# A change to a kernel

A Trainium2 kernel in raw Bass for eight cores. Each change is traced through the code before it is run; then its result is given, and at the end why.

## The inputs

The reference program's inputs, by name, type and shape, before any split over the cores:

~~~text
x: float32 [128, 32, 512]
itok_B_0_15: int32 [128]
itok_B_3_7: int32 [128]
itok_B_2_6: int32 [128]
itok_B_0_7: int32 [128]
itok_B_2182_4065: int32 [128]
_lenS: int32 [128]
L0_cond_weights: float32 [16, 32, 32]
L1_cond_A: float32 [8, 512, 16]
L1_cond_B: float32 [8, 16, 512]
L2_cond_W_gate: float32 [1376, 512]
L2_cond_W_up: float32 [1376, 512]
L2_cond_W_down: float32 [512, 1376]
L2_cond_A_gate: float32 [1, 16, 16, 512]
L2_cond_B_gate: float32 [1, 16, 1376, 16]
L2_cond_A_up: float32 [1, 16, 16, 512]
L2_cond_B_up: float32 [1, 16, 1376, 16]
L2_cond_A_down: float32 [1, 16, 16, 1376]
L2_cond_B_down: float32 [1, 16, 512, 16]
L3_cond_W_sess: float32 [8, 32, 64]
L3_cond_b_sess: float32 [8, 64]
L3_cond_W2: float32 [64, 32]
L3_cond_b2: float32 [32]
~~~

## The kernel

This version passes the check below. Parts that the changes do not touch are left out, as marked.

~~~python
import numpy as np
import concourse.bass as bass
import concourse.mybir as mybir
F32, R32, I32 = mybir.dt.float32, mybir.dt.float32r, mybir.dt.int32
ALU, ACT = mybir.AluOpType, mybir.ActivationFunctionType
CORES = 8
BATCH, CH, T = 128, 32, 512
P = 128
NB = BATCH // CORES
NT = NB * CH
G = NT // P
GB = P // CH
Q = 2
QB = NB // Q
QT = NT // Q
KH = T // P
F = 1376
FC = -(-F // P)
RK = 16
NA0, NA1, NA2, NS = 16, 8, 16, 8
HID, SRC = 64, 32
SIDE = P // 2
SCALE2 = 0.5
EARLY = 4
B0 = EARLY * 2 * P
B1 = 2 * F - B0 + T
DEFER = 5
NOW = FC - DEFER
PARTS = [(g, 0, T) for g in range(G - 1)] + [(G - 1, 0, T // 2), (G - 1, T // 2, T // 2)]
LATE = len(PARTS) - 1
DVE_LOW = (2, LATE)
WRAW, WRING, BRING, DRAW, DRING, ARING = 3, 2, 3, 3, 5, 6
WARM = 7
ADRAW = 3
AW = 32
AS = NB * RK // AW
AU = (FC + 1) // 2
AD_FROM, AD_OVER = 2, 2
RANK_LAG = 3
B3_AT = 3
I_C0, I_C3, I_C2, I_C1, I_LEN, I_SEQ, I_S, I_P0, I_P3, I_P2, I_PD, I_CD = 0, 4, 12, 14, 30, 38, 42, 43, 44, 45, 46, 47
I_CA, I_PA = I_CD + AS, I_CD + AS + G
NI = I_PA + G
K_ID, K_CH, K_AD = 0, P, P + 1
NK = P + 2
def width(c):
    return min(P, F - c * P)
def build_program():
    from contextlib import ExitStack
    nc = bass.Bass("TRN2", target_bir_lowering=False)
    def given(name, shape, dt=F32):
        return nc.dram_tensor(name, shape, dt, kind="ExternalInput").ap()
    x = given("x", [NT, T])
    ids = given("ids", [P, NI], I32)
    consts = given("consts", [P, NK])
    mask8_t = given("mask8_t", [P, QT])
    w0t = given("w0t", [NA0 * CH * GB, P])
    b1t = given("b1t", [P, KH * P])
    a1t = given("a1t", [P, T])
    agu_t = given("agu_t", [2 * NA2 * RK, T])
    ad_t = given("ad_t", [NA2 * RK * GB, FC * AW])
    bt0_t = given("bt0_t", [NA2 * RK, B0])
    bt1_t = given("bt1_t", [NA2 * RK, B1])
# ... lines 64 to 69 left out
    out = nc.dram_tensor("out", [NT, T], F32, kind="ExternalOutput").ap()
    ctx = ExitStack()
    with ctx:
        def sb(name, shape, dt):
            return ctx.enter_context(nc.sbuf_tensor(name, shape, dt))
        def sem(name):
            return ctx.enter_context(nc.semaphore(name))
        def sems(name, n):
            return [sem(f"{name}{i}") for i in range(n)]
        def f(ap):
            return ap.bitcast(F32)
        def at(place):
            here = [place]
            def alloc(name, shape, dt):
                n = 4
                for s in shape[1:]:
                    n *= s
                t = nc.alloc_sbuf_tensor_at(name, shape, dt, offset=here[0])
                here[0] += -(-n // 32) * 32
                return t
            return alloc
        kc = sb("kc", [P, NK], F32)
        mask8 = sb("mask8", [P, QT], F32)
        lead = sb("lead", [P, 1], F32)
        identr = sb("identr", [P, P], R32)
        idt = sb("idt", [P, NI], I32)
        idx0, idx3, idx2 = sb("idx0", [P, G], I32), sb("idx3", [P, 2 * G], I32), sb("idx2", [P, Q], I32)
        idxa, idxd = sb("idxa", [P, G], I32), sb("idxd", [P, AS], I32)
        chosen1 = sb("chosen1", [P, NB], F32)
        live = sb("live", [P, 2 * G], F32)
        seqf = sb("seqf", [P, G], F32)
        steps = sb("steps", [P, T], F32)
        b3raw, b3col = sb("b3raw", [NB, P], F32), sb("b3col", [P, 2 * G], F32)
        b2col = sb("b2col", [P, 1], F32)
        w2raw, w2h, w2l = sb("w2raw", [P, 3 * HID], F32), sb("w2h", [P, 3 * HID], R32), sb("w2l", [P, 3 * HID], R32)
        ident = kc[:, K_ID:K_ID + P]
        at_x = nc.sbuf_base
        xth, xtl = sb("xth", [P, KH, NT], R32), sb("xtl", [P, KH, NT], R32)
        place = at(at_x)
# ... lines 109 to 121 left out
        place = at(at_bt0)
# ... lines 123 to 126 left out
        b1raw, b1h, b1l = sb("b1raw", [P, KH * P], F32), sb("b1h", [P, KH * P], R32), sb("b1l", [P, KH * P], R32)
        a1raw, a1h, a1l = sb("a1raw", [P, T], F32), sb("a1h", [P, T], R32), sb("a1l", [P, T], R32)
        place = at(at_l1)
        w3raw, bdl = place("w3raw", [P, 2 * G, P], F32), place("bdl", [P, G, T], R32)
        at_w0 = nc.sbuf_base
        bdh = sb("bdh", [P, G, T], R32)
        place = at(at_w0)
        w0raw, w0i = place("w0raw", [P, G, P], F32), place("w0i", [P, G, P], F32)
        at_bt1 = nc.sbuf_base
        btraw1 = sb("btraw1", [P, Q, B1], F32)
        agt = at(at_bt1)("agt", [P, G, KH * P], F32)
        at_act = nc.sbuf_base
        actr = sb("actr", [P, ARING, 2, NT], R32)
        acth, actl = actr[:, :, 0, :], actr[:, :, 1, :]
        xraw = at(at_act)("xraw", [P, G, T], F32)
        place = at(at_act)
        x2full = place("x2full", [P, KH, NT], F32)
        tgm = place("tgm", [P, 2, NT], F32)
        adraw = at(at_act + ADRAW * 2 * NT * 4)("adraw", [P, AS, FC * AW], F32)
        assert AS * FC * AW <= (ARING - ADRAW) * 2 * NT
        at_wd = nc.sbuf_base
        wdh, wdl = sb("wdh", [P, DRING, T], R32), sb("wdl", [P, DRING, T], R32)
        aguraw = at(at_wd)("aguraw", [P, G, T], F32)
        at_wgu = nc.sbuf_base
        wgraw = sb("wgraw", [P, WRAW, 2 * KH * P], F32)
        wgh, wgl = sb("wgh", [P, WRING, 2 * KH * P], R32), sb("wgl", [P, WRING, 2 * KH * P], R32)
        bth, btl = sb("bth", [P, BRING, Q, 2 * P], R32), sb("btl", [P, BRING, Q, 2 * P], R32)
        place = at(at_wgu)
# ... lines 155 to 158 left out
        xp = ctx.enter_context(nc.psum_tensor("xp", [P, G, T], F32))
        turn = [ctx.enter_context(nc.psum_tensor(f"turn{i}", [P, 512], F32)) for i in range(3)]
        rank = ctx.enter_context(nc.psum_tensor("rank", [P, 512], F32))
        def x3_sums(n):
            g, a, w = PARTS[n]
            return xp[:, 0, 0:w] if n == LATE else xp[:, g, a:a + w]
        def x3_kept(n):
            return x3f[:, n, :] if n < G - 1 else x3_sums(n)
        def steps_of(n):
            _, a, w = PARTS[n]
            return slice(a, a + w)
        def hidden(n, h):
            if n < G - 1:
                return [[turn[0], turn[1]], [turn[2], rank]][n % 2][h][:]
            w = PARTS[n][2]
            return (rank if n == LATE else turn[2])[:, h * w:(h + 1) * w]
        def mlp_out(n):
            if n < G - 1:
                return hidden(n, 0)
            w = PARTS[n][2]
            return turn[2][:, 0:w] if n == LATE else xp[:, 1, 0:w]
        def second_low(n):
            return (s_gl_dve, DVE_LOW.index(n) + 1) if n in DVE_LOW else (s_gl[1], n + 1 - len([i for i in DVE_LOW if i < n]))
        def before(n):
            return min(n - 2, 1)
        d_ids, d_consts, d_small, d_mask = sem("d_ids"), sem("d_consts"), sem("d_small"), sem("d_mask")
        d_x, d_w0 = sems("d_x", G), sems("d_w0", G)
        d_b1, d_a1 = sem("d_b1"), sem("d_a1")
        d_agu = sems("d_agu", G)
        d_ad, d_bt0, d_bt1, d_w3, d_b3 = (sem(f"d_{n}") for n in ("ad", "bt0", "bt1", "w3", "b3"))
        d_wgu, d_wd = sems("d_wgu", WRAW), sems("d_wd", DRAW)
        d_out = sems("d_out", 2)
        s_warm, s_idx, s_cols, s_steps, s_identr = sem("s_warm"), sem("s_idx"), sem("s_cols"), sem("s_steps"), sem("s_identr")
        s_w0i, s_zero, s_x2f = sem("s_w0i"), sem("s_zero"), sem("s_x2f")
        s_l1wh, s_b1l, s_a1l = sem("s_l1wh"), sem("s_b1l"), sem("s_a1l")
        s_l0, s_x1h, s_x1l, s_x2h, s_x2l = (sem(f"s_{n}") for n in ("l0", "x1h", "x1l", "x2h", "x2l"))
        s_l1a, s_l1b = sem("s_l1a"), sem("s_l1b")
        s_t1m, s_t1h, s_t1l = sem("s_t1m"), sem("s_t1h"), sem("s_t1l")
        s_agut, s_agt = sem("s_agut"), sem("s_agt")
# ... lines 198 to 211 left out
        TURNS = ([("agu", 0), ("t1", 1), ("agu", 1), ("agu", 2), ("agu", 3)]
                 + [(n, c) for c in range(B3_AT + 1) for n in ("gate", "up")]
                 + [("b3", 0)] + [(n, c) for c in range(B3_AT + 1, FC) for n in ("gate", "up")])
        def bank(what):
            return turn[TURNS.index(what) % 3]
        def bank_free(eng, what):
            i = TURNS.index(what)
            if i < 3:
                return
            n, u = TURNS[i - 3]
            eng.wait_ge({"t1": s_t1m, "agu": s_agt, "b3": s_b3c, "gate": s_sil, "up": s_mul}[n], u + 1)
        def side(odd):
            return slice(odd * SIDE, (odd + 1) * SIDE)
        def tokens(ap, odd):
            return ap.rearrange("p (q o n) -> p q o n", o=2, n=P)[:, :, odd, :]
        def half(ap, q):
            return ap[:, :, q * QT:(q + 1) * QT]
        def xp_half(q):
            return xp[:, 2 * q:2 * q + 2, :].rearrange("p b (k n) -> p (b k) n", k=2)
        def t1_bank(q):
            return bank(("t1", q)) if q else rank
        def cols(q):
            return slice(q * QT, (q + 1) * QT)
        def wgu_cols(c):
            return slice(2 * KH * P * c, 2 * KH * P * c + 2 * KH * width(c))
        def raw_b(c):
            m = 2 * width(c)
            return btraw0[:, :, 2 * P * c:2 * P * c + m] if c < EARLY else btraw1[:, :, 2 * P * c - B0:2 * P * c - B0 + m]
        def ad_chunks(u):
            return 2 * u, min(FC, 2 * u + 2)
        def ad_at(c):
            turn_of = c - AD_FROM
            return range(AU * turn_of // AD_OVER, AU * (turn_of + 1) // AD_OVER) if 0 <= turn_of < AD_OVER else range(0)
        def ad_piece(ap, u):
            a, z = ad_chunks(u)
            return ap[:, a:z, :]
        def b_arrived(eng, c):
            eng.wait_ge(*((d_bt0, 16 * Q) if c < EARLY else (d_bt1, 16 * Q)))
        block = ctx.enter_context(nc.Block())
        @block.sync
        def _(sp):
            sp.dma_start(idt[:], ids).then_inc(d_ids, 16)
            def load_x(g):
                sp.dma_start(xraw[:, g, :], x[g * P:(g + 1) * P, :]).then_inc(d_x[g], 16)
            sp.dma_start(kc[:], consts).then_inc(d_consts, 16)
            load_x(0)
            load_x(1)
            sp.dma_start(b1raw[:], b1t).then_inc(d_b1, 16)
            sp.wait_ge(d_x[0], 16)
            load_x(2)
            sp.wait_ge(d_w0[0], 16)
            load_x(3)
            def load_wgu(c):
                if c >= WRAW:
                    sp.wait_ge(s_wgl, c - WRAW + 1)
                sp.dma_start(wgraw[:, c % WRAW, 0:2 * KH * width(c)], wgu_t[:, wgu_cols(c)]).then_inc(d_wgu[c % WRAW], 16)
            def load_wd(c):
                if c >= DRAW:
                    sp.wait_ge(s_wdl, c - DRAW + 1)
                sp.dma_start(wdraw[0:width(c), c % DRAW, :], wd_t[c * P:c * P + width(c), :]).then_inc(d_wd[c % DRAW], 16)
            sp.wait_ge(d_w0[1], 16)
            sp.dma_start(a1raw[:], a1t).then_inc(d_a1, 16)
            sp.wait_ge(d_agu[1], 16)
            load_wgu(0)
            sp.dma_start(mask8[:], mask8_t).then_inc(d_mask, 16)
            sp.wait_ge(d_bt0, 16 * Q)
            load_wgu(1)
            load_wd(0)
            for dst, src in ((w2raw, w2t), (b2col, b2t)):
                sp.dma_start(dst[:], src).then_inc(d_small, 16)
            for c in range(1, FC):
                if c + 1 < FC:
                    load_wgu(c + 1)
                load_wd(c)
            for n, (g, _, _) in enumerate(PARTS):
                sp.wait_ge(*((s_f2, n + 1) if n < G - 1 else (s_f2_last, n - G + 2)))
                sp.dma_start(out[g * P:(g + 1) * P, steps_of(n)], fo[:, g % 2, steps_of(n)]).then_inc(d_out[g % 2], 16)
            for i, done in enumerate(d_out):
                sp.wait_ge(done, 16 * len([g for g, _, _ in PARTS if g % 2 == i]))
        @block.gpsimd
        def _(pool):
            def gather(dst, table, idx, col, done, rows=P):
                nc.gpsimd.indirect_dma_start(
                    dst, None, table, bass.IndirectOffsetOnAxis(idx[0:rows, col:col + 1], 0)).then_inc(done, 16)
            nc.gpsimd.iota(steps[:], pattern=[[1, T]], base=0, channel_multiplier=0,
                           allow_small_or_imprecise_dtypes=True).then_inc(s_steps, 1)
            pool.wait_ge(s_idx, 1)
            for g in range(G):
                gather(w0raw[:, g, :], w0t, idx0, g, d_w0[g])
            pool.wait_ge(s_idx, 5)
            for g in range(G):
                gather(aguraw[:, g, :], agu_t, idxa, g, d_agu[g])
            def low(dst, src, high, s):
                nc.gpsimd.tensor_tensor(dst, src, f(high), ALU.subtract).then_inc(s, 1)
            def b_low(c):
                pool.wait_ge(s_bth, c + 1)
                m = 2 * width(c)
                low(btl[:, c % BRING, :, 0:m], raw_b(c), bth[:, c % BRING, :, 0:m], s_btl)
            def act_low(c):
                pool.wait_ge(s_acth, c + 1)
                m = width(c)
                low(actl[0:m, c % ARING, :], actf[0:m, c % 2, :], acth[0:m, c % ARING, :], s_actl)
            for q in range(Q):
                gather(btraw0[:, q, :], bt0_t, idx2, q, d_bt0)
            def ad_gathers(a, z):
                for b in range(a, z):
                    gather(adraw[:, b, :], ad_t, idxd, b, d_ad)
            pool.wait_ge(s_l1b, Q)
            ad_gathers(0, 2)
            b_low(0)
# ... lines 322 to 340 left out
            def gelu_low(n):
                g, t = PARTS[n][0], steps_of(n)
                pool.wait_ge(s_gh[1], n + 1)
                if n >= 2:
                    pool.wait_ge(s_o, before(n) + 1)
                low(gl[:, g % 2, 1, t], graw[:, g % 2, 1, t], gh[:, g % 2, 1, t], second_low(n)[0])
            def residual(n):
                pool.wait_ge(s_f1, n + 1)
                nc.gpsimd.tensor_tensor(fo[:, n % 2, :], x3_kept(n), fo[:, n % 2, :], ALU.add).then_inc(s_f2, 1)
# ... lines 350 to 356 left out
        def _(act):
            def copy(dst, src, s):
                nc.scalar.activation(dst, src, ACT.Copy).then_inc(s, 1)
            def w_high(c):
                act.wait_ge(d_wgu[c % WRAW], 16 * (c // WRAW + 1))
                if c >= WRING:
                    act.wait_ge(s_up, c - WRING + 1)
                m = 2 * KH * width(c)
                copy(wgh[:, c % WRING, 0:m], wgraw[:, c % WRAW, 0:m], s_wgh)
            def b_high(c):
                b_arrived(act, c)
                if c >= BRING:
                    act.wait_ge(s_up, c - BRING + 1)
                m = 2 * width(c)
                copy(bth[:, c % BRING, :, 0:m], raw_b(c), s_bth)
# ... lines 372 to 378 left out
            def silu(c):
                act.wait_ge(s_gate, c + 1)
                if c >= 2:
                    act.wait_ge(s_mul, c - 1)
                nc.scalar.activation(sil[0:width(c), c % 2, :], bank(("gate", c))[0:width(c), :], ACT.Silu).then_inc(s_sil, 1)
# ... lines 384 to 390 left out
            def x1_high(q):
                act.wait_ge(s_l0, 2 * q + 2)
                copy(half(xth, q), xp_half(q), s_x1h)
            def t1_high(q):
                act.wait_ge(s_t1m, q + 1)
                copy(t1h[:, cols(q)], tm[:, cols(q)], s_t1h)
            def x2_high(q):
                act.wait_ge(s_l1b, q + 1)
                copy(half(xth, q), xp_half(q), s_x2h)
            def x2_full(q):
                act.wait_ge(s_l1b, q + 1)
                copy(half(x2full, q), xp_half(q), s_x2f)
            def agu_copy(g):
                act.wait_ge(s_agut, g + 1)
                copy(agt[:, g, :], bank(("agu", g))[:], s_agt)
            def ad_high(u):
                if u == 0:
                    act.wait_ge(s_adt, AS)
                copy(ad_piece(adh, u), ad_piece(adt, u), s_adh)
            def tg_high(w):
                act.wait_ge(s_tgm, 2 * (w + 1))
                copy(tgu_h[:, w, :], tgm[:, w, :], s_tgh)
            act.wait_ge(s_warm, 1)
            nc.scalar.activation(lead[:], tm[:, 0:1], ACT.Copy)
            act.wait_ge(d_b1, 16)
            copy(b1h[:], b1raw[:], s_l1wh)
            act.wait_ge(d_consts, 16)
            copy(identr[:], ident, s_identr)
            x1_high(0)
            x1_high(1)
            act.wait_ge(d_a1, 16)
            copy(a1h[:], a1raw[:], s_l1wh)
            t1_high(0)
            agu_copy(0)
# ... lines 425 to 505 left out
        def _(dve):
            def low(dst, src, high, s):
                nc.vector.tensor_tensor(dst, src, f(high), ALU.subtract).then_inc(s, 1)
            def w_low(c):
                dve.wait_ge(s_wgh, c + 1)
                m = 2 * KH * width(c)
                low(wgl[:, c % WRING, 0:m], wgraw[:, c % WRAW, 0:m], wgh[:, c % WRING, 0:m], s_wgl)
            def wd_low(c):
                dve.wait_ge(s_wdh, c + 1)
                m = width(c)
                low(wdl[0:m, c % DRING, :], wdraw[0:m, c % DRAW, :], wdh[0:m, c % DRING, :], s_wdl)
            def mul(c):
                dve.wait_ge(s_sil, c + 1)
                dve.wait_ge(s_up, c + 1)
                if c >= 2:
                    dve.wait_ge(s_actl, c - 1)
                m = width(c)
                nc.vector.tensor_tensor(actf[0:m, c % 2, :], bank(("up", c))[0:m, :], sil[0:m, c % 2, :], ALU.mult).then_inc(s_mul, 1)
            def w0_plus(g):
                dve.wait_ge(d_w0[g], 16)
                nc.vector.tensor_tensor(w0i[:, g, :], w0raw[:, g, :], ident, ALU.add).then_inc(s_w0i, 1)
            def x1_low(q):
                dve.wait_ge(s_x1h, q + 1)
                low(half(xtl, q), xp_half(q), half(xth, q), s_x1l)
            def t1_mask(q):
                dve.wait_ge(s_l1a, q + 1)
                nc.vector.tensor_tensor(
                    tm[:, cols(q)].rearrange("p (b c) -> p b c", c=CH), t1_bank(q)[:, 0:QT].rearrange("p (b c) -> p b c", c=CH),
                    chosen1[:, q * QB:(q + 1) * QB].unsqueeze(2).broadcast_to([P, QB, CH]), ALU.mult).then_inc(s_t1m, 1)
            def t1_low(q):
                dve.wait_ge(s_t1h, q + 1)
                low(t1l[:, cols(q)], tm[:, cols(q)], t1h[:, cols(q)], s_t1l)
            def x2_low(q):
                dve.wait_ge(s_x2h, q + 1)
                low(half(xtl, q), xp_half(q), half(xth, q), s_x2l)
            def ad_turn(b):
                nc.vector.transpose(adt[:, :, b * AW:(b + 1) * AW], adraw[:, b, :].rearrange("p (c s) -> p c s", s=AW)).then_inc(s_adt, 1)
            def ad_low(u):
                dve.wait_ge(s_adh, u + 1)
                low(ad_piece(adl, u), ad_piece(adt, u), ad_piece(adh, u), s_adl)
            def tg_mask(w):
                if w == 0:
                    dve.wait_ge(s_l2a, 1)
                    dve.wait_ge(s_zero, 1)
                    dve.wait_ge(d_mask, 16)
                for odd in range(2):
                    src = odd ^ w
                    nc.vector.scalar_tensor_tensor(
                        out=tokens(tgm[side(odd), w, :], odd), in0=tokens(rank[side(src)], odd), scalar=SCALE2,
                        in1=mask8[side(src), src * P:src * P + P].unsqueeze(1).broadcast_to([SIDE, Q, P]),
                        op0=ALU.mult, op1=ALU.mult).then_inc(s_tgm, 1)
            def tg_low(w):
                dve.wait_ge(s_tgh, w + 1)
                low(tgu_l[:, w, :], tgm[:, w, :], tgu_h[:, w, :], s_tgl)
            def const(k):
                return kc[:, k:k + 1]
            nc.vector.memset(tm[:], 0.0).then_inc(s_warm, 1)
            dve.wait_ge(d_ids, 16)
            for dst, o, n, k, per in ((idx0, I_C0, G, I_P0, CH * GB), (idx2, I_C2, Q, I_P2, RK), (idx3, I_C3, 2 * G, I_P3, CH * 2),
                                       (idxd, I_CD, AS, I_PD, RK * GB)):
                nc.vector.scalar_tensor_tensor(out=dst[:], in0=idt[:, o:o + n], scalar=float(per),
                                               in1=idt[:, k:k + 1].broadcast_to([P, n]), op0=ALU.mult, op1=ALU.add).then_inc(s_idx, 1)
            nc.vector.scalar_tensor_tensor(out=idxa[:], in0=idt[:, I_CA:I_CA + G], scalar=float(RK),
                                           in1=idt[:, I_PA:I_PA + G], op0=ALU.mult, op1=ALU.add).then_inc(s_idx, 1)
            dve.wait_ge(d_consts, 16)
            nc.vector.tensor_scalar(chosen1[:], idt[:, I_C1:I_C1 + NB], const(K_AD), None, ALU.is_equal).then_inc(s_cols, 1)
            nc.vector.tensor_scalar(live[:], idt[:, I_LEN:I_LEN + 2 * G], const(K_CH), None, ALU.is_gt).then_inc(s_cols, 1)
            nc.vector.tensor_copy(seqf[:], idt[:, I_SEQ:I_SEQ + G]).then_inc(s_cols, 1)
            nc.vector.memset(tgm[:], 0.0).then_inc(s_zero, 1)
            w0_plus(0)
            w0_plus(1)
            dve.wait_ge(s_l1wh, 1)
            low(b1l[:], b1raw[:], b1h[:], s_b1l)
            w0_plus(2)
            w0_plus(3)
            x1_low(0)
            x1_low(1)
            dve.wait_ge(s_cols, 3)
# ... lines 584 to 633 left out
            def td_mask(odd):
                nc.vector.scalar_tensor_tensor(
                    out=tokens(tm[side(odd)], odd), in0=tokens(rank[side(odd)], odd), scalar=SCALE2,
                    in1=mask8[side(odd), odd * P:odd * P + P].unsqueeze(1).broadcast_to([SIDE, Q, P]),
                    op0=ALU.mult, op1=ALU.mult).then_inc(s_tdm, 1)
            def td_low(odd):
                dve.wait_ge(s_tdh, odd + 1)
                low(tokens(td[side(1 - odd)], odd), tokens(tm[side(odd)], odd), tokens(td[side(odd)], odd), s_tdl)
# ... lines 642 to 645 left out
            def x3_keep(n):
                dve.wait_ge(s_x3, n + 1)
                nc.vector.tensor_copy(x3_kept(n), x3_sums(n)).then_inc(s_x3f, 1)
# ... lines 649 to 662 left out
            def gelu_low(n, sides=(0,)):
                g, t = PARTS[n][0], steps_of(n)
                for h in sides:
                    dve.wait_ge(s_gh[h], n + 1)
                    low(gl[:, g % 2, h, t], graw[:, g % 2, h, t], gh[:, g % 2, h, t], second_low(n)[0] if h else s_gl[0])
# ... lines 668 to 675 left out
            def residual(n):
                g, t = PARTS[n][0], steps_of(n)
                dve.wait_ge(s_f1, n + 1)
                nc.vector.tensor_tensor(fo[:, g % 2, t], x3_kept(n), fo[:, g % 2, t], ALU.add).then_inc(s_f2_last, 1)
# ... lines 680 to 705 left out
        def _(pe):
            def mm(dst, stat, mov, start, stop):
                return nc.tensor.matmul(dst, stat, mov, start=start, stop=stop, skip_group_check=True)
            def passes(dst, sh, sl, mh, ml, first, last):
                mm(dst, sh, mh, first, False)
                mm(dst, sl, mh, False, False)
                return mm(dst, sh, ml, False, last)
            def tr(dst, src, n):
                return nc.tensor.transpose(dst, src, ident[0:n, 0:n])
            def chunk(ap, k):
                return ap[:, k * P:(k + 1) * P]
            def high_passes(dst, sh, sl, mh, first):
                mm(dst, sh, mh, first, False)
                return mm(dst, sl, mh, False, False)
            def layer0(g):
                q = g // 2
                pe.wait_ge(d_x[g], 16)
                pe.wait_ge(s_w0i, g + 1)
                for k in range(KH):
                    last = mm(xp_half(q)[:, k, g % 2 * P:(g % 2 + 1) * P], chunk(xraw[:, g], k), w0i[:, g, :],
                              g % 2 == 0 and k % 2 == 0, False)
                last.then_inc(s_l0, 1)
            def layer1_a(q):
                if q == 0:
                    pe.wait_ge(s_b1l, 1)
                else:
                    bank_free(pe, ("t1", q))
                pe.wait_ge(s_x1h, q + 1)
                for k in range(KH):
                    high_passes(t1_bank(q)[:, 0:QT], chunk(b1h, k), chunk(b1l, k), half(xth, q)[:, k], k == 0)
                pe.wait_ge(s_x1l, q + 1)
                for k in range(KH):
                    last = mm(t1_bank(q)[:, 0:QT], chunk(b1h, k), half(xtl, q)[:, k], False, k == KH - 1)
                last.then_inc(s_l1a, 1)
            def layer1_b(q):
# ... lines 741 to 746 left out
                for k in range(KH):
                    last = mm(xp_half(q)[:, k], chunk(a1h, k), t1l[:, cols(q)], False, True)
                last.then_inc(s_l1b, 1)
            def turn_agu(g):
                pe.wait_ge(d_agu[g], 16)
                bank_free(pe, ("agu", g))
                for k in range(KH):
                    last = tr(chunk(bank(("agu", g)), k), aguraw[:, g, k * P:(k + 1) * P], P)
                last.then_inc(s_agut, 1)
            def rank_gu(g):
                if g == 0:
                    pe.wait_ge(s_t1m, 1)
                pe.wait_ge(s_agt, g + 1)
                pe.wait_ge(s_x2f, g // 2 + 1)
                for k in range(KH):
                    last = mm(chunk(rank, g), chunk(agt[:, g], k), x2full[:, k, g * P:(g + 1) * P], k == 0, k == KH - 1)
                if g == G - 1:
                    last.then_inc(s_l2a, 1)
            def turn_x2(g):
                pe.wait_ge(s_x2l, g // 2 + 1)
                for k in range(KH):
                    nc.tensor.matmul(chunk(xp[:, g], k), x2full[:, k, g * P:(g + 1) * P], ident, start=k == 0, stop=False,
                                     is_transpose=True, skip_group_check=True)
            def gate_up(c):
                m = width(c)
                for w, (name, done) in enumerate((("gate", s_gate), ("up", s_up))):
                    pe.wait_ge(s_wgl, c + 1)
                    bank_free(pe, (name, c))
                    dst = bank((name, c))[0:m, :]
                    for k in range(KH):
                        o = (w * KH + k) * m
                        passes(dst, wgh[:, c % WRING, o:o + m], wgl[:, c % WRING, o:o + m], xth[:, k], xtl[:, k], k == 0, False)
                    if c == 0:
                        pe.wait_ge(s_tgl, w + 1)
                    pe.wait_ge(s_btl, c + 1)
                    for q in range(Q):
                        t, b = slice(q * QT, (q + 1) * QT), slice(w * m, (w + 1) * m)
                        last = passes(dst[:, t], bth[:, c % BRING, q, b], btl[:, c % BRING, q, b],
                                      tgu_h[:, w, t], tgu_l[:, w, t], False, True)
                    last.then_inc(done, 1)
            def down(c, g, dst=None, of=slice(0, T)):
                m, i = width(c), c % ARING
                t = slice(g * P, (g + 1) * P)
                return passes(xp[:, g, of] if dst is None else dst, acth[0:m, i, t], actl[0:m, i, t],
                              wdh[0:m, c % DRING, of], wdl[0:m, c % DRING, of], False, False)
# ... lines 792 to 802 left out
            def parts_ready(c):
                pe.wait_ge(s_actl, c + 1)
                pe.wait_ge(s_wdl, c + 1)
            def down_now(c):
                parts_ready(c)
                for g in range(G):
                    down(c, g)
# ... lines 810 to 827 left out
            def layer3_b(n):
# ... lines 829 to 835 left out
                for h in range(2):
# ... lines 837 to 840 left out
                    last = mm(mlp_out(n), w2h[:, o:o + P], gl[:, g % 2, h, t], False, h == 1)
                last.then_inc(s_o, 1)
            pe.wait_ge(s_warm, 1)
            for _ in range(WARM):
                mm(rank[:, 0:QT], tm[:, 0:P], tm[:, 0:QT], True, True)
            pe.wait_ge(d_consts, 16)
            for g in range(G):
                layer0(g)
            layer1_a(0)
            turn_agu(0)
            layer1_a(1)
            turn_agu(1)
            layer1_b(0)
# ... lines 854 to 878 left out
            def downs(g, chunks):
                for c in chunks:
                    down(NOW + c, g)
            def downs_half(n, chunks):
                for c in chunks:
                    down(NOW + c, G - 1, x3_sums(n), steps_of(n))
# ... lines 885 to 912 left out
    return nc
def tables(a):
    f = lambda name: np.asarray(a[name], dtype=np.float32)
    w0 = np.zeros((NA0, CH, GB, GB, CH), np.float32)
    for j in range(GB):
        w0[:, :, j, j, :] = f("L0_cond_weights")
    w3 = np.zeros((NS, CH, 2, 2, HID), np.float32)
    for j in range(2):
        w3[:, :, j, j, :] = f("L3_cond_W_sess")
    w2 = np.zeros((P, 3 * HID), np.float32)
    for j in range(2):
        w2[HID * j:HID * j + HID, HID + SRC * j:HID + SRC * j + SRC] = f("L3_cond_W2")
    rows = lambda t: t.reshape(NA2 * RK, -1)
    turned = lambda t: t.transpose(0, 2, 1)
    bg, bu = rows(turned(f("L2_cond_B_gate")[0])), rows(turned(f("L2_cond_B_up")[0]))
    wg, wu = (f(n).T.reshape(KH, P, F).transpose(1, 0, 2) for n in ("L2_cond_W_gate", "L2_cond_W_up"))
    cut = [slice(c * P, c * P + width(c)) for c in range(FC)]
    bt = np.concatenate([t[:, s] for s in cut for t in (bg, bu)], 1)
    wgu = np.concatenate([t[:, :, s].reshape(P, -1) for s in cut for t in (wg, wu)], 1)
    ad = np.zeros((NA2, RK, FC * P), np.float32)
    ad[:, :, 0:F] = f("L2_cond_A_down")[0]
    consts = np.zeros((P, NK), np.float32)
    p = np.arange(P)
    consts[:, K_ID:K_ID + P] = np.eye(P)
    consts[:, K_CH] = p % CH
    consts[:, K_AD] = p // RK
    c = np.ascontiguousarray
    return {
        "consts": consts,
        "mask8_t": ((p[:, None] // RK) == (np.arange(QT)[None, :] // CH)).astype(np.float32),
        "w0t": c(w0.reshape(-1, P)),
        "b1t": c(f("L1_cond_B").reshape(NA1 * RK, KH, P).transpose(2, 1, 0).reshape(P, KH * P)),
        "a1t": c(turned(f("L1_cond_A")).reshape(NA1 * RK, T)),
        "agu_t": c(np.concatenate([rows(f("L2_cond_A_gate")[0]), rows(f("L2_cond_A_up")[0])], 0)),
        "ad_t": c(ad.reshape(NA2, RK, FC, GB, AW).transpose(0, 1, 3, 2, 4).reshape(NA2 * RK * GB, FC * AW)),
        "bt0_t": c(bt[:, 0:B0]),
        "bt1_t": c(np.concatenate([bt[:, B0:], rows(turned(f("L2_cond_B_down")[0]))], 1)),
        "wgu_t": c(wgu),
        "wd_t": c(f("L2_cond_W_down").T),
        "w3t": c(w3.reshape(-1, P)),
        "b3t": c(np.concatenate([f("L3_cond_b_sess")] * 2, 1)),
        "w2t": w2,
        "b2t": c(np.tile(f("L3_cond_b2"), GB).reshape(P, 1)),
    }
def integers(a, core):
    own = lambda name: np.asarray(a[name], dtype=np.int32)[core * NB:(core + 1) * NB]
    by_group = lambda v: np.repeat(v.reshape(G, GB), CH, 1).T
    by_side = lambda v: np.tile(np.repeat(v.reshape(2 * G, 2), CH, 1), (1, 2)).T
    ids = np.zeros((P, NI), np.int32)
    ids[:, I_C0:I_C0 + G] = by_group(own("itok_B_0_15"))
    ids[:, I_C3:I_C3 + 2 * G] = by_side(own("itok_B_0_7"))
    ids[:, I_C2:I_C2 + Q] = np.repeat(own("itok_B_2_6").reshape(Q, QB), RK, 1).T
    ids[:, I_C1:I_C1 + NB] = own("itok_B_3_7")[None, :]
    ids[:, I_LEN:I_LEN + 2 * G] = by_side(own("_lenS"))
    ids[:, I_SEQ:I_SEQ + G] = by_group(own("itok_B_2182_4065"))
    ids[0:NB, I_S] = own("itok_B_0_7")
    p = np.arange(P)
    ids[:, I_CD:I_CD + AS] = own("itok_B_2_6").reshape(AS, 2).T[p % AW // RK]
    ids[:, I_PD] = p % RK * GB + p // AW
    ids[:, I_CA:I_CA + G] = np.tile(np.repeat(own("itok_B_2_6").reshape(G, GB), RK, 1), (1, 2)).T
    ids[:, I_PA:I_PA + G] = (p % RK)[:, None] + NA2 * RK * ((p // SIDE)[:, None] ^ (np.arange(G) % 2)[None, :])
    ids[:, I_P0], ids[:, I_P3], ids[:, I_P2] = (p % CH) * GB + p // CH, (p % CH) * 2 + (p % SIDE) // CH, p % RK
    return ids
def kernel(**inputs):
    from concourse.bass_utils import run_bass_kernel_spmd
    nc = build_program()
    shared = tables(inputs)
    x = np.asarray(inputs["x"], dtype=np.float32).reshape(CORES, NT, T)
    maps = [dict(shared, x=np.ascontiguousarray(x[i]), ids=integers(inputs, i)) for i in range(CORES)]
    res = run_bass_kernel_spmd(nc, maps, core_ids=list(range(CORES)))
    return np.stack([res.results[i]["out"] for i in range(CORES)]).reshape(BATCH, CH, T)
~~~

## The check

Each version is built for the chip and then run in the instruction-level simulator with its race detector on. The run must end, and the outputs must be finite and agree with the reference within bounds. A version can fail by a data race, a semaphore race, a deadlock, NaN or inf, wrong values, a read of memory that it has not written, or a refusal by the build. The simulator fills memory that was never written with NaN and refuses most reads of bytes that still belong to an earlier tile.

## Change 1, to the kernel above

~~~diff
--- before.py
+++ after.py
@@ -30,19 +30,20 @@
 LATE = len(PARTS) - 1
 DVE_LOW = (2, LATE)
 WRAW, WRING, BRING, DRAW, DRING, ARING = 3, 2, 3, 3, 5, 6
-WARM = 7
+WARM = 5
 ADRAW = 3
+POOL_PICK = (1, 3)
 AW = 32
 AS = NB * RK // AW
 AU = (FC + 1) // 2
 AD_FROM, AD_OVER = 2, 2
 RANK_LAG = 3
 B3_AT = 3
-I_C0, I_C3, I_C2, I_C1, I_LEN, I_SEQ, I_S, I_P0, I_P3, I_P2, I_PD, I_CD = 0, 4, 12, 14, 30, 38, 42, 43, 44, 45, 46, 47
-I_CA, I_PA = I_CD + AS, I_CD + AS + G
-NI = I_PA + G
-K_ID, K_CH, K_AD = 0, P, P + 1
-NK = P + 2
+I_C0, I_C3, I_C2, I_C1, I_LEN, I_SEQ, I_S, I_P3, I_P2, I_PD, I_CD = 0, 4, 12, 14, 30, 38, 42, 43, 44, 45, 46
+I_KIND = I_CD + AS
+NI = I_KIND + NA0
+K_CH, K_AD, K_UNIT = 0, 1, 2
+NK = K_UNIT + CH
 def width(c):
     return min(P, F - c * P)
 def build_program():
@@ -50,14 +51,14 @@
     nc = bass.Bass("TRN2", target_bir_lowering=False)
     def given(name, shape, dt=F32):
         return nc.dram_tensor(name, shape, dt, kind="ExternalInput").ap()
-    x = given("x", [NT, T])
-    ids = given("ids", [P, NI], I32)
-    consts = given("consts", [P, NK])
+    x = given("x", [P, G * T])
+    ids = given("ids", [P, NI + NK], I32)
+    eye = given("eye", [P, P])
     mask8_t = given("mask8_t", [P, QT])
-    w0t = given("w0t", [NA0 * CH * GB, P])
+    w0t = given("w0t", [P, CH * NA0])
     b1t = given("b1t", [P, KH * P])
     a1t = given("a1t", [P, T])
-    agu_t = given("agu_t", [2 * NA2 * RK, T])
+    agu_t = given("agu_t", [NA2 * RK, 2 * T])
     ad_t = given("ad_t", [NA2 * RK * GB, FC * AW])
     bt0_t = given("bt0_t", [NA2 * RK, B0])
     bt1_t = given("bt1_t", [NA2 * RK, B1])
@@ -88,13 +89,12 @@
                 here[0] += -(-n // 32) * 32
                 return t
             return alloc
-        kc = sb("kc", [P, NK], F32)
+        ident = sb("ident", [P, P], F32)
         mask8 = sb("mask8", [P, QT], F32)
         lead = sb("lead", [P, 1], F32)
         identr = sb("identr", [P, P], R32)
-        idt = sb("idt", [P, NI], I32)
-        idx0, idx3, idx2 = sb("idx0", [P, G], I32), sb("idx3", [P, 2 * G], I32), sb("idx2", [P, Q], I32)
-        idxa, idxd = sb("idxa", [P, G], I32), sb("idxd", [P, AS], I32)
+        idt = sb("idt", [P, NI + NK], I32)
+        idx3, idx2, idxd = sb("idx3", [P, 2 * G], I32), sb("idx2", [P, Q], I32), sb("idxd", [P, AS], I32)
         chosen1 = sb("chosen1", [P, NB], F32)
         live = sb("live", [P, 2 * G], F32)
         seqf = sb("seqf", [P, G], F32)
@@ -102,7 +102,7 @@
         b3raw, b3col = sb("b3raw", [NB, P], F32), sb("b3col", [P, 2 * G], F32)
         b2col = sb("b2col", [P, 1], F32)
         w2raw, w2h, w2l = sb("w2raw", [P, 3 * HID], F32), sb("w2h", [P, 3 * HID], R32), sb("w2l", [P, 3 * HID], R32)
-        ident = kc[:, K_ID:K_ID + P]
+        kc = idt[:, NI:NI + NK].bitcast(F32)
         at_x = nc.sbuf_base
         xth, xtl = sb("xth", [P, KH, NT], R32), sb("xtl", [P, KH, NT], R32)
         place = at(at_x)
@@ -131,10 +131,11 @@
         at_w0 = nc.sbuf_base
         bdh = sb("bdh", [P, G, T], R32)
         place = at(at_w0)
-        w0raw, w0i = place("w0raw", [P, G, P], F32), place("w0i", [P, G, P], F32)
+        w0raw, w0i = place("w0raw", [P, CH, NA0], F32), place("w0i", [P, G, P], F32)
+        chosen0, w0sel = place("chosen0", [P, G, NA0], F32), place("w0sel", [P, G, CH], F32)
         at_bt1 = nc.sbuf_base
         btraw1 = sb("btraw1", [P, Q, B1], F32)
-        agt = at(at_bt1)("agt", [P, G, KH * P], F32)
+        agt = at(at_bt1)("agt", [P, Q, 2 * KH, 2, SIDE], F32)
         at_act = nc.sbuf_base
         actr = sb("actr", [P, ARING, 2, NT], R32)
         acth, actl = actr[:, :, 0, :], actr[:, :, 1, :]
@@ -143,10 +144,11 @@
         x2full = place("x2full", [P, KH, NT], F32)
         tgm = place("tgm", [P, 2, NT], F32)
         adraw = at(at_act + ADRAW * 2 * NT * 4)("adraw", [P, AS, FC * AW], F32)
+        w0pick = at(at_act + ADRAW * 2 * NT * 4)("w0pick", [P, G, CH, NA0], F32)
         assert AS * FC * AW <= (ARING - ADRAW) * 2 * NT
         at_wd = nc.sbuf_base
         wdh, wdl = sb("wdh", [P, DRING, T], R32), sb("wdl", [P, DRING, T], R32)
-        aguraw = at(at_wd)("aguraw", [P, G, T], F32)
+        aguraw = at(at_wd)("aguraw", [P, Q, 2 * T], F32)
         at_wgu = nc.sbuf_base
         wgraw = sb("wgraw", [P, WRAW, 2 * KH * P], F32)
         wgh, wgl = sb("wgh", [P, WRING, 2 * KH * P], R32), sb("wgl", [P, WRING, 2 * KH * P], R32)
@@ -182,13 +184,14 @@
         def before(n):
             return min(n - 2, 1)
         d_ids, d_consts, d_small, d_mask = sem("d_ids"), sem("d_consts"), sem("d_small"), sem("d_mask")
-        d_x, d_w0 = sems("d_x", G), sems("d_w0", G)
+        d_x, d_w0 = sems("d_x", Q), sem("d_w0")
         d_b1, d_a1 = sem("d_b1"), sem("d_a1")
-        d_agu = sems("d_agu", G)
+        d_agu = sems("d_agu", Q)
         d_ad, d_bt0, d_bt1, d_w3, d_b3 = (sem(f"d_{n}") for n in ("ad", "bt0", "bt1", "w3", "b3"))
         d_wgu, d_wd = sems("d_wgu", WRAW), sems("d_wd", DRAW)
         d_out = sems("d_out", 2)
         s_warm, s_idx, s_cols, s_steps, s_identr = sem("s_warm"), sem("s_idx"), sem("s_cols"), sem("s_steps"), sem("s_identr")
+        s_chosen0, s_picked = sem("s_chosen0"), sem("s_picked")
         s_w0i, s_zero, s_x2f = sem("s_w0i"), sem("s_zero"), sem("s_x2f")
         s_l1wh, s_b1l, s_a1l = sem("s_l1wh"), sem("s_b1l"), sem("s_a1l")
         s_l0, s_x1h, s_x1l, s_x2h, s_x2l = (sem(f"s_{n}") for n in ("l0", "x1h", "x1l", "x2h", "x2l"))
@@ -247,20 +250,21 @@
             return ap[:, a:z, :]
         def b_arrived(eng, c):
             eng.wait_ge(*((d_bt0, 16 * Q) if c < EARLY else (d_bt1, 16 * Q)))
+        def pick_w0(engine, g):
+            return engine.tensor_tensor(w0pick[:, g], w0raw[:], chosen0[:, g, :].unsqueeze(1).broadcast_to([P, CH, NA0]), ALU.mult)
         block = ctx.enter_context(nc.Block())
         @block.sync
         def _(sp):
             sp.dma_start(idt[:], ids).then_inc(d_ids, 16)
-            def load_x(g):
-                sp.dma_start(xraw[:, g, :], x[g * P:(g + 1) * P, :]).then_inc(d_x[g], 16)
-            sp.dma_start(kc[:], consts).then_inc(d_consts, 16)
+            def load_x(q):
+                sp.dma_start(xraw[:, 2 * q:2 * q + 2, :].rearrange("p g t -> p (g t)"),
+                             x[:, 2 * q * T:(2 * q + 2) * T]).then_inc(d_x[q], 16)
+            sp.dma_start(w0raw[:].rearrange("p d k -> p (d k)"), w0t).then_inc(d_w0, 16)
             load_x(0)
+            sp.dma_start(b1raw[:], b1t).then_inc(d_b1, 16)
             load_x(1)
-            sp.dma_start(b1raw[:], b1t).then_inc(d_b1, 16)
-            sp.wait_ge(d_x[0], 16)
-            load_x(2)
-            sp.wait_ge(d_w0[0], 16)
-            load_x(3)
+            sp.dma_start(ident[:], eye).then_inc(d_consts, 16)
+            sp.dma_start(a1raw[:], a1t).then_inc(d_a1, 16)
             def load_wgu(c):
                 if c >= WRAW:
                     sp.wait_ge(s_wgl, c - WRAW + 1)
@@ -269,9 +273,7 @@
                 if c >= DRAW:
                     sp.wait_ge(s_wdl, c - DRAW + 1)
                 sp.dma_start(wdraw[0:width(c), c % DRAW, :], wd_t[c * P:c * P + width(c), :]).then_inc(d_wd[c % DRAW], 16)
-            sp.wait_ge(d_w0[1], 16)
-            sp.dma_start(a1raw[:], a1t).then_inc(d_a1, 16)
-            sp.wait_ge(d_agu[1], 16)
+            sp.wait_ge(d_agu[0], 16)
             load_wgu(0)
             sp.dma_start(mask8[:], mask8_t).then_inc(d_mask, 16)
             sp.wait_ge(d_bt0, 16 * Q)
@@ -295,12 +297,14 @@
                     dst, None, table, bass.IndirectOffsetOnAxis(idx[0:rows, col:col + 1], 0)).then_inc(done, 16)
             nc.gpsimd.iota(steps[:], pattern=[[1, T]], base=0, channel_multiplier=0,
                            allow_small_or_imprecise_dtypes=True).then_inc(s_steps, 1)
+            pool.wait_ge(d_w0, 16)
+            pool.wait_ge(s_chosen0, 1)
+            for g in POOL_PICK:
+                pick_w0(nc.gpsimd, g).then_inc(s_picked, 1)
             pool.wait_ge(s_idx, 1)
-            for g in range(G):
-                gather(w0raw[:, g, :], w0t, idx0, g, d_w0[g])
-            pool.wait_ge(s_idx, 5)
-            for g in range(G):
-                gather(aguraw[:, g, :], agu_t, idxa, g, d_agu[g])
+            pool.wait_ge(d_x[1], 16)
+            for q in range(Q):
+                gather(aguraw[:, q, :], agu_t, idx2, q, d_agu[q])
             def low(dst, src, high, s):
                 nc.gpsimd.tensor_tensor(dst, src, f(high), ALU.subtract).then_inc(s, 1)
             def b_low(c):
@@ -313,6 +317,7 @@
                 low(actl[0:m, c % ARING, :], actf[0:m, c % 2, :], acth[0:m, c % ARING, :], s_actl)
             for q in range(Q):
                 gather(btraw0[:, q, :], bt0_t, idx2, q, d_bt0)
+            pool.wait_ge(s_idx, 3)
             def ad_gathers(a, z):
                 for b in range(a, z):
                     gather(adraw[:, b, :], ad_t, idxd, b, d_ad)
@@ -400,9 +405,9 @@
             def x2_full(q):
                 act.wait_ge(s_l1b, q + 1)
                 copy(half(x2full, q), xp_half(q), s_x2f)
-            def agu_copy(g):
-                act.wait_ge(s_agut, g + 1)
-                copy(agt[:, g, :], bank(("agu", g))[:], s_agt)
+            def agu_copy(i):
+                act.wait_ge(s_agut, i + 1)
+                copy(agt[:, i // 2, :, i % 2, :], bank(("agu", i))[:].rearrange("p (k n) -> p k n", n=SIDE), s_agt)
             def ad_high(u):
                 if u == 0:
                     act.wait_ge(s_adt, AS)
@@ -414,10 +419,10 @@
             nc.scalar.activation(lead[:], tm[:, 0:1], ACT.Copy)
             act.wait_ge(d_b1, 16)
             copy(b1h[:], b1raw[:], s_l1wh)
-            act.wait_ge(d_consts, 16)
-            copy(identr[:], ident, s_identr)
             x1_high(0)
             x1_high(1)
+            act.wait_ge(d_consts, 16)
+            copy(identr[:], ident[:], s_identr)
             act.wait_ge(d_a1, 16)
             copy(a1h[:], a1raw[:], s_l1wh)
             t1_high(0)
@@ -521,9 +526,15 @@
                     dve.wait_ge(s_actl, c - 1)
                 m = width(c)
                 nc.vector.tensor_tensor(actf[0:m, c % 2, :], bank(("up", c))[0:m, :], sil[0:m, c % 2, :], ALU.mult).then_inc(s_mul, 1)
+            def w0_sum(g):
+                if g in POOL_PICK:
+                    dve.wait_ge(s_picked, POOL_PICK.index(g) + 1)
+                nc.vector.tensor_reduce(w0sel[:, g, :], w0pick[:, g], axis=mybir.AxisListType.X, op=ALU.add)
             def w0_plus(g):
-                dve.wait_ge(d_w0[g], 16)
-                nc.vector.tensor_tensor(w0i[:, g, :], w0raw[:, g, :], ident, ALU.add).then_inc(s_w0i, 1)
+                for j in range(GB):
+                    own = slice(j * CH, (j + 1) * CH)
+                    last = nc.vector.tensor_tensor(w0i[own, g, own], w0sel[own, g, :], kc[own, K_UNIT:NK], ALU.add)
+                last.then_inc(s_w0i, 1)
             def x1_low(q):
                 dve.wait_ge(s_x1h, q + 1)
                 low(half(xtl, q), xp_half(q), half(xth, q), s_x1l)
@@ -549,10 +560,9 @@
                     dve.wait_ge(s_zero, 1)
                     dve.wait_ge(d_mask, 16)
                 for odd in range(2):
-                    src = odd ^ w
                     nc.vector.scalar_tensor_tensor(
-                        out=tokens(tgm[side(odd), w, :], odd), in0=tokens(rank[side(src)], odd), scalar=SCALE2,
-                        in1=mask8[side(src), src * P:src * P + P].unsqueeze(1).broadcast_to([SIDE, Q, P]),
+                        out=tokens(tgm[side(odd), w, :], odd), in0=tokens(rank[side(w)], odd), scalar=SCALE2,
+                        in1=mask8[side(w), w * P:w * P + P].unsqueeze(1).broadcast_to([SIDE, Q, P]),
                         op0=ALU.mult, op1=ALU.mult).then_inc(s_tgm, 1)
             def tg_low(w):
                 dve.wait_ge(s_tgh, w + 1)
@@ -560,24 +570,28 @@
             def const(k):
                 return kc[:, k:k + 1]
             nc.vector.memset(tm[:], 0.0).then_inc(s_warm, 1)
+            nc.vector.memset(w0i[:], 0.0)
             dve.wait_ge(d_ids, 16)
-            for dst, o, n, k, per in ((idx0, I_C0, G, I_P0, CH * GB), (idx2, I_C2, Q, I_P2, RK), (idx3, I_C3, 2 * G, I_P3, CH * 2),
-                                       (idxd, I_CD, AS, I_PD, RK * GB)):
+            nc.vector.tensor_tensor(chosen0[:], idt[:, I_C0:I_C0 + G].unsqueeze(2).broadcast_to([P, G, NA0]),
+                                    idt[:, I_KIND:I_KIND + NA0].unsqueeze(1).broadcast_to([P, G, NA0]), ALU.is_equal).then_inc(s_chosen0, 1)
+            def indices(dst, o, n, k, per):
                 nc.vector.scalar_tensor_tensor(out=dst[:], in0=idt[:, o:o + n], scalar=float(per),
                                                in1=idt[:, k:k + 1].broadcast_to([P, n]), op0=ALU.mult, op1=ALU.add).then_inc(s_idx, 1)
-            nc.vector.scalar_tensor_tensor(out=idxa[:], in0=idt[:, I_CA:I_CA + G], scalar=float(RK),
-                                           in1=idt[:, I_PA:I_PA + G], op0=ALU.mult, op1=ALU.add).then_inc(s_idx, 1)
-            dve.wait_ge(d_consts, 16)
+            indices(idx2, I_C2, Q, I_P2, RK)
+            dve.wait_ge(d_w0, 16)
+            for g in range(G):
+                if g not in POOL_PICK:
+                    pick_w0(nc.vector, g)
+                w0_sum(g)
+                w0_plus(g)
+            indices(idx3, I_C3, 2 * G, I_P3, CH * 2)
+            indices(idxd, I_CD, AS, I_PD, RK * GB)
             nc.vector.tensor_scalar(chosen1[:], idt[:, I_C1:I_C1 + NB], const(K_AD), None, ALU.is_equal).then_inc(s_cols, 1)
             nc.vector.tensor_scalar(live[:], idt[:, I_LEN:I_LEN + 2 * G], const(K_CH), None, ALU.is_gt).then_inc(s_cols, 1)
             nc.vector.tensor_copy(seqf[:], idt[:, I_SEQ:I_SEQ + G]).then_inc(s_cols, 1)
             nc.vector.memset(tgm[:], 0.0).then_inc(s_zero, 1)
-            w0_plus(0)
-            w0_plus(1)
             dve.wait_ge(s_l1wh, 1)
             low(b1l[:], b1raw[:], b1h[:], s_b1l)
-            w0_plus(2)
-            w0_plus(3)
             x1_low(0)
             x1_low(1)
             dve.wait_ge(s_cols, 3)
@@ -719,7 +733,7 @@
                 return mm(dst, sl, mh, False, False)
             def layer0(g):
                 q = g // 2
-                pe.wait_ge(d_x[g], 16)
+                pe.wait_ge(d_x[q], 16)
                 pe.wait_ge(s_w0i, g + 1)
                 for k in range(KH):
                     last = mm(xp_half(q)[:, k, g % 2 * P:(g % 2 + 1) * P], chunk(xraw[:, g], k), w0i[:, g, :],
@@ -747,25 +761,25 @@
                 for k in range(KH):
                     last = mm(xp_half(q)[:, k], chunk(a1h, k), t1l[:, cols(q)], False, True)
                 last.then_inc(s_l1b, 1)
-            def turn_agu(g):
-                pe.wait_ge(d_agu[g], 16)
-                bank_free(pe, ("agu", g))
+            def turn_agu(i):
+                pe.wait_ge(d_agu[i // 2], 16)
+                bank_free(pe, ("agu", i))
                 for k in range(KH):
-                    last = tr(chunk(bank(("agu", g)), k), aguraw[:, g, k * P:(k + 1) * P], P)
+                    last = tr(chunk(bank(("agu", i)), k), chunk(aguraw[:, i // 2], i % 2 * KH + k), P)
                 last.then_inc(s_agut, 1)
             def rank_gu(g):
                 if g == 0:
                     pe.wait_ge(s_t1m, 1)
-                pe.wait_ge(s_agt, g + 1)
+                pe.wait_ge(s_agt, 2 * (g // 2) + 2)
                 pe.wait_ge(s_x2f, g // 2 + 1)
                 for k in range(KH):
-                    last = mm(chunk(rank, g), chunk(agt[:, g], k), x2full[:, k, g * P:(g + 1) * P], k == 0, k == KH - 1)
+                    last = mm(chunk(rank, g), agt[:, g // 2, 2 * k + g % 2, :, :].rearrange("p w n -> p (w n)"), x2full[:, k, g * P:(g + 1) * P], k == 0, k == KH - 1)
                 if g == G - 1:
                     last.then_inc(s_l2a, 1)
             def turn_x2(g):
                 pe.wait_ge(s_x2l, g // 2 + 1)
                 for k in range(KH):
-                    nc.tensor.matmul(chunk(xp[:, g], k), x2full[:, k, g * P:(g + 1) * P], ident, start=k == 0, stop=False,
+                    nc.tensor.matmul(chunk(xp[:, g], k), x2full[:, k, g * P:(g + 1) * P], ident[:], start=k == 0, stop=False,
                                      is_transpose=True, skip_group_check=True)
             def gate_up(c):
                 m = width(c)
@@ -843,10 +857,10 @@
             pe.wait_ge(s_warm, 1)
             for _ in range(WARM):
                 mm(rank[:, 0:QT], tm[:, 0:P], tm[:, 0:QT], True, True)
-            pe.wait_ge(d_consts, 16)
             for g in range(G):
                 layer0(g)
             layer1_a(0)
+            pe.wait_ge(d_consts, 16)
             turn_agu(0)
             layer1_a(1)
             turn_agu(1)
@@ -913,9 +927,6 @@
     return nc
 def tables(a):
     f = lambda name: np.asarray(a[name], dtype=np.float32)
-    w0 = np.zeros((NA0, CH, GB, GB, CH), np.float32)
-    for j in range(GB):
-        w0[:, :, j, j, :] = f("L0_cond_weights")
     w3 = np.zeros((NS, CH, 2, 2, HID), np.float32)
     for j in range(2):
         w3[:, :, j, j, :] = f("L3_cond_W_sess")
@@ -931,19 +942,15 @@
     wgu = np.concatenate([t[:, :, s].reshape(P, -1) for s in cut for t in (wg, wu)], 1)
     ad = np.zeros((NA2, RK, FC * P), np.float32)
     ad[:, :, 0:F] = f("L2_cond_A_down")[0]
-    consts = np.zeros((P, NK), np.float32)
     p = np.arange(P)
-    consts[:, K_ID:K_ID + P] = np.eye(P)
-    consts[:, K_CH] = p % CH
-    consts[:, K_AD] = p // RK
     c = np.ascontiguousarray
     return {
-        "consts": consts,
+        "eye": np.eye(P, dtype=np.float32),
         "mask8_t": ((p[:, None] // RK) == (np.arange(QT)[None, :] // CH)).astype(np.float32),
-        "w0t": c(w0.reshape(-1, P)),
+        "w0t": c(np.tile(f("L0_cond_weights").transpose(1, 2, 0).reshape(CH, CH * NA0), (GB, 1))),
         "b1t": c(f("L1_cond_B").reshape(NA1 * RK, KH, P).transpose(2, 1, 0).reshape(P, KH * P)),
         "a1t": c(turned(f("L1_cond_A")).reshape(NA1 * RK, T)),
-        "agu_t": c(np.concatenate([rows(f("L2_cond_A_gate")[0]), rows(f("L2_cond_A_up")[0])], 0)),
+        "agu_t": c(np.concatenate([rows(f("L2_cond_A_gate")[0]), rows(f("L2_cond_A_up")[0])], 1)),
         "ad_t": c(ad.reshape(NA2, RK, FC, GB, AW).transpose(0, 1, 3, 2, 4).reshape(NA2 * RK * GB, FC * AW)),
         "bt0_t": c(bt[:, 0:B0]),
         "bt1_t": c(np.concatenate([bt[:, B0:], rows(turned(f("L2_cond_B_down")[0]))], 1)),
@@ -958,7 +965,7 @@
     own = lambda name: np.asarray(a[name], dtype=np.int32)[core * NB:(core + 1) * NB]
     by_group = lambda v: np.repeat(v.reshape(G, GB), CH, 1).T
     by_side = lambda v: np.tile(np.repeat(v.reshape(2 * G, 2), CH, 1), (1, 2)).T
-    ids = np.zeros((P, NI), np.int32)
+    ids = np.zeros((P, NI + NK), np.int32)
     ids[:, I_C0:I_C0 + G] = by_group(own("itok_B_0_15"))
     ids[:, I_C3:I_C3 + 2 * G] = by_side(own("itok_B_0_7"))
     ids[:, I_C2:I_C2 + Q] = np.repeat(own("itok_B_2_6").reshape(Q, QB), RK, 1).T
@@ -969,15 +976,18 @@
     p = np.arange(P)
     ids[:, I_CD:I_CD + AS] = own("itok_B_2_6").reshape(AS, 2).T[p % AW // RK]
     ids[:, I_PD] = p % RK * GB + p // AW
-    ids[:, I_CA:I_CA + G] = np.tile(np.repeat(own("itok_B_2_6").reshape(G, GB), RK, 1), (1, 2)).T
-    ids[:, I_PA:I_PA + G] = (p % RK)[:, None] + NA2 * RK * ((p // SIDE)[:, None] ^ (np.arange(G) % 2)[None, :])
-    ids[:, I_P0], ids[:, I_P3], ids[:, I_P2] = (p % CH) * GB + p // CH, (p % CH) * 2 + (p % SIDE) // CH, p % RK
+    ids[:, I_KIND:I_KIND + NA0] = np.arange(NA0)[None, :]
+    ids[:, I_P3], ids[:, I_P2] = (p % CH) * 2 + (p % SIDE) // CH, p % RK
+    consts = np.zeros((P, NK), np.float32)
+    consts[:, K_CH], consts[:, K_AD] = p % CH, p // RK
+    consts[:, K_UNIT:] = (p % CH)[:, None] == np.arange(CH)[None, :]
+    ids[:, NI:] = consts.view(np.int32)
     return ids
 def kernel(**inputs):
     from concourse.bass_utils import run_bass_kernel_spmd
     nc = build_program()
     shared = tables(inputs)
-    x = np.asarray(inputs["x"], dtype=np.float32).reshape(CORES, NT, T)
+    x = np.asarray(inputs["x"], dtype=np.float32).reshape(CORES, G, P, T).transpose(0, 2, 1, 3).reshape(CORES, P, G * T)
     maps = [dict(shared, x=np.ascontiguousarray(x[i]), ids=integers(inputs, i)) for i in range(CORES)]
     res = run_bass_kernel_spmd(nc, maps, core_ids=list(range(CORES)))
     return np.stack([res.results[i]["out"] for i in range(CORES)]).reshape(BATCH, CH, T)
~~~

### Trace

1. The hunks in order.
   - Constants: `WARM` 7 to 5, new `POOL_PICK = (1, 3)`, the `I_*` and `K_*` columns renumbered.
   - Inputs: `x` is [128, 2048], `ids` carries the constants as extra columns, `eye` is new, `w0t` is [128, 512], `agu_t` is [256, 1024].
   - SBUF: `ident` is its own buffer and `kc` a float view of `idt`. `w0raw`, `w0i`, `chosen0`, `w0sel` sit at `at_w0`. `agt`, `w0pick`, `aguraw` are new shapes or places.
   - Semaphores: `d_x` has 2, `d_w0` 1, `d_agu` 2; `s_chosen0` and `s_picked` are new.
   - SP: fewer, larger loads. Pool: two picks replace the w0 gathers; two agu gathers replace four.
   - ACT: `agu_copy` writes a split view; the identity copy moves.
   - DVE: `w0_sum`, split `w0_plus`, `memset(w0i)`, `chosen0`, reordered index work, `tg_mask` source sides.
   - PE: waits and operands of `layer0`, `turn_agu`, `rank_gu`. Host: tables follow.

2. Space at `at_w0`. `w0raw` is 32*16*4 = 2048 bytes, `w0i` 4*128*4 = 2048, `chosen0` 4*16*4 = 256, `w0sel` 4*32*4 = 512. The sum is 4864, inside `bdh`, which is 4*512*4 = 8192 bytes.

3. Does `w0pick` cover live bytes? It starts at `ADRAW * 2 * NT * 4` = 12288 past `at_act` and has 4*32*16*4 = 8192 bytes. `xraw` takes 0 to 8191; `x2full` and `tgm` end at 12288. Only `adraw` and later `actr` slots share it. The gathers into `adraw` follow `pool.wait_ge(s_l1b, Q)`, far downstream of `s_w0i`. No overlap in the early phase.

4. Values of layer 0. The old row for kind k, partition p was `k*CH*GB + (p%CH)*GB + p//CH`, a block with 32 useful columns. The new `w0t` holds [i, o, kind] tiled four times. Multiplying by the one-hot `chosen0[:, g, :]` and summing over the last axis gives weight[kind, p%32, o]. `w0_plus` puts it at `w0i[own, g, own]` plus `K_UNIT`, which is the 32-wide identity. Blocks off the diagonal need the zero from `nc.vector.memset(w0i[:], 0.0)`. The arithmetic is equal.

5. Operand legality. For j = 2, `w0sel[64:96]` and `kc[64:96]` start in the same quadrant and the output starts at 64 too. The Trainium skill's VectorE page (two SBUF inputs in different quadrants) has no case here. Pool's pick has all operands in SBUF. `chosen0` compares small int32 values and writes fp32; `kc` holds float bits read as F32. These are legal.

6. The order on DVE in the w0 chain for g = 0. The printed sequence is:
   - `nc.vector.memset(w0i[:], 0.0)` with no increment;
   - `nc.vector.tensor_tensor(chosen0[:], ...).then_inc(s_chosen0, 1)`;
   - `indices(idx2, ...)`;
   - `dve.wait_ge(d_w0, 16)`;
   - `pick_w0(nc.vector, 0)`, which reads `chosen0` and writes `w0pick[:, 0]`, no increment;
   - `tensor_reduce(w0sel[:, 0, :], w0pick[:, 0], ...)`, no increment;
   - four `tensor_tensor(w0i[own, 0, own], w0sel[own, 0, :], ...)`, an increment on the last only.
   
   Is the pick ordered after the write of `chosen0`? The only wait on `s_chosen0` is `pool.wait_ge(s_chosen0, 1)`. DVE waits on `d_w0`, which SP's load of `w0raw` raises with no dependence on DVE. So nothing on DVE before this pick waits for its own `chosen0`.

7. Is the reduce ordered after the pick? For g = 0, `if g in POOL_PICK` is false, so no wait stands between the write of `w0pick[:, 0]` and its read by the next instruction. The same holds for `w0sel[:, 0, :]`, written by the reduce and read at once by `w0_plus(0)`. For g = 1, `dve.wait_ge(s_picked, 1)` covers Pool's write of `w0pick[:, 1]`, but `w0sel[:, 1, :]` still goes from reduce to add with no wait. g = 2 repeats g = 0 and g = 3 repeats g = 1.

8. Does queue order on VectorE suffice? The Trainium skill's VectorE page says that the drain after each op does not make a same-engine read-after-write safe; measured stale reads occur, and a semaphore removes them. The page also records one intervening DVE op as removing them on the chip, so `chosen0` with `indices(idx2)` between may survive there. The pick-reduce-add chain has adjacent producers and consumers, so that observation does not help it.

9. Does the surrounding code treat such pairs as needing a wait? `tgm` is cleared by DVE with `s_zero`, and `tg_mask` on DVE has `dve.wait_ge(s_zero, 1)`. `chosen1`, `live`, `seqf` raise `s_cols`, and DVE executes `dve.wait_ge(s_cols, 3)` before what follows. `td_low` reads DVE's `tm` after `s_tdh`, a semaphore that ACT raises. These are explicit completion waits inside one engine, and the new chain has none. The `memset` of `w0i` against the block writes is a write-after-write with no wait of the same kind.

10. The Pool side. `pool.wait_ge(d_w0, 16)` and `pool.wait_ge(s_chosen0, 1)` precede the picks. `s_picked` reaches 1 and 2, and `POOL_PICK.index(g) + 1` gives 1 for g = 1 and 2 for g = 3. The agu gathers wait `s_idx` 1, raised by `idx2` first; `s_idx` 3 covers `idx3` and `idxd`. Each count agrees.

11. Adapter layout. `turn_agu(i)` turns column blocks `i % 2 * KH + k` of pair `i // 2`. `agu_copy(i)` places its eight 64-column pieces at `agt[:, i // 2, :, i % 2, :]`. For g = 3, k = 2, `rank_gu` takes piece 5 of pair 1, gate then up, so rank rows 0 to 63 are gate and 64 to 127 up. `tg_mask` reads `rank[side(w)]` with `mask8[side(w), w*P...]`, whose rows 64 to 127 match columns 128 to 255. The values agree.

12. Could `rank_gu` deadlock? For g = 2 it now waits `s_agt` 4, where before it waited 3. The order of `turn_agu(3)` against `rank_gu(2)` on PE is in left-out lines, so that stays open. The other PE moves are plain: `d_x[q]` covers both groups of a half, and `ident` is awaited before the first transpose.

13. Weighing. The data flow, space and cross-engine counts close. The unordered DVE pairs `chosen0` to pick, `w0pick` to reduce, `w0sel` to add, and `memset` to add are on every schedule, at the start of the run. A race detector should report one of them before any output is compared. The `rank_gu` question is only possible and comes later. The forecast is a data race on SBUF in the w0 chain.

Verdict before the run: it fails with a data race (chance of passing: 7 in 100).

### Result

The version failed with a data race.

~~~text
RaceCondition: Single-core race (core 0)
READ(chosen0_54) without proper synchronization with prior op WRITE(chosen0_54) which is DVE instruction #3, but this READ is only synchronized with DVE instructions through #0.
Prior Instruction I-532 : DVE TensorTensor out=[dt.float32@chosen0_54_set:[[64, 128], [1, 64]]] in=[dt.int32@idt_set:[[104, 128], [1, 4], [0, 16]], dt.int32@idt_set+54:[[104, 128], [0, 4], [1, 16]]] op=AluOpType.is_equal  update:S[s_chosen0]++1
Current Instruction I-535 : DVE TensorTensor out=[dt.float32@w0pick_61_set:[[2048, 128], [1, 512]]] in=[dt.float32@w0raw_52_set:[[512, 128], [1, 512]], dt.float32@chosen0_54_set:[[64, 128], [0, 32], [1, 16]]] op=AluOpType.mult 
~~~

## Trying a fix

Step 6 found it: the message's I-535 is the g = 0 DVE pick reading chosen0 from I-532, DVE #3, with DVE synchronized only through #0. Steps 7 and 9 name the sibling pairs. Each needs a DVE wait on its producer's completion; other engines' waits cannot supply it.

~~~diff
--- before.py
+++ after.py
@@ -193,4 +193,5 @@
         s_warm, s_idx, s_cols, s_steps, s_identr = sem("s_warm"), sem("s_idx"), sem("s_cols"), sem("s_steps"), sem("s_identr")
         s_chosen0, s_picked = sem("s_chosen0"), sem("s_picked")
+        s_w0z, s_dpick, s_w0sel = sem("s_w0z"), sem("s_dpick"), sem("s_w0sel")
         s_w0i, s_zero, s_x2f = sem("s_w0i"), sem("s_zero"), sem("s_x2f")
         s_l1wh, s_b1l, s_a1l = sem("s_l1wh"), sem("s_b1l"), sem("s_a1l")
@@ -530,6 +531,9 @@
                 if g in POOL_PICK:
                     dve.wait_ge(s_picked, POOL_PICK.index(g) + 1)
-                nc.vector.tensor_reduce(w0sel[:, g, :], w0pick[:, g], axis=mybir.AxisListType.X, op=ALU.add)
+                else:
+                    dve.wait_ge(s_dpick, g + 1 - len([i for i in POOL_PICK if i < g]))
+                nc.vector.tensor_reduce(w0sel[:, g, :], w0pick[:, g], axis=mybir.AxisListType.X, op=ALU.add).then_inc(s_w0sel, 1)
             def w0_plus(g):
+                dve.wait_ge(s_w0sel, g + 1)
                 for j in range(GB):
                     own = slice(j * CH, (j + 1) * CH)
@@ -571,5 +575,5 @@
                 return kc[:, k:k + 1]
             nc.vector.memset(tm[:], 0.0).then_inc(s_warm, 1)
-            nc.vector.memset(w0i[:], 0.0)
+            nc.vector.memset(w0i[:], 0.0).then_inc(s_w0z, 1)
             dve.wait_ge(d_ids, 16)
             nc.vector.tensor_tensor(chosen0[:], idt[:, I_C0:I_C0 + G].unsqueeze(2).broadcast_to([P, G, NA0]),
@@ -580,7 +584,9 @@
             indices(idx2, I_C2, Q, I_P2, RK)
             dve.wait_ge(d_w0, 16)
+            dve.wait_ge(s_chosen0, 1)
+            dve.wait_ge(s_w0z, 1)
             for g in range(G):
                 if g not in POOL_PICK:
-                    pick_w0(nc.vector, g)
+                    pick_w0(nc.vector, g).then_inc(s_dpick, 1)
                 w0_sum(g)
                 w0_plus(g)
~~~

All four pairs now have completion waits: s_chosen0 and s_w0z reach 1, s_dpick reaches 1 and 2 for groups 0 and 2, and s_w0sel reaches g + 1. Every wait follows its increment in DVE order, so none can block itself. The remaining risks are the left-out PE order around rank_gu, and the four block adds sharing one s_w0i increment. Both look likely to hold. Chance of passing: 86 in 100.

The patched version passed the check.

The run confirms the patch: the check passes, though the patched version was not run on a chip. It cures the fault, and both Pool picks and the new layouts stay. The pass also settles the left-out `rank_gu` order for the simulator. `chosen0` is written after the `memset` of `w0i` in the DVE queue, and the message counts order as "through #0", so the `s_chosen0` wait likely covers the `memset` too. "other engines' waits cannot supply it" is too broad: before the g = 2 pick, `s_picked` at 1 already brings `chosen0` through Pool's `pool.wait_ge(s_chosen0, 1)`.

## Why change 1 failed

The detector's rule, seen in the message, is that queue order on DVE does not order a write before a later DVE read. A wait must cover the write, directly or through another engine, or an explicit drain must stand between.

The old kernel had no such chain: `w0_plus` read gathered `w0raw` after `d_w0[g]`.

On a chip, the Trainium skill's VectorE page says the drain does not make a same-engine read-after-write safe, but that one intervening DVE op removed the stale read. `indices(idx2, ...)` stands between the reported pair, so that pair is likely harmless. The adjacent `w0pick` to reduce and `w0sel` to first add have nothing between them and start in the same quadrant, so stale reads are possible there; the page's measured cases are a per-partition scalar operand and the tail of a tile, not these shapes. Not run.

The trace in hindsight. The forecast was right. Step 6 decided it and names the reported pair; steps 7 and 8 add the adjacent pairs.

Step 9 names ACT as the source of `s_tdh`, which rests on left-out lines. If ACT raises it, that example is a wait through another engine, so the step's "inside one engine" does not fit it.

Step 12 left `s_agt` 4 against 3 open. The patched version keeps that wait and passes, so it does not deadlock in the simulator. The same pass supports the values of steps 4 and 11.

To carry over. When a change replaces loaded data by a chain of VectorE instructions that feed each other, check each producer and consumer pair for a DVE wait that reaches the increment of the producer or of a later DVE compute instruction, directly or through another engine, or for an explicit drain between them. A wait on a load that has no dependence on DVE, or one placed only on Pool, does not cover it.
